# A change to a kernel

A Trainium2 kernel in raw Bass. Each change is traced through the code before it is run; then its result is given, and at the end why.

## The inputs

From the reference program:

~~~python
kernel_name = 'mk_adaln_attn_ffn_d2_seqx_r4_0cb072'
~~~

The reference program's inputs, by name, type and shape:

~~~text
x: float32 [8, 512, 256]
condB_tauraws: float32 [8]
cond_256: float32 [8, 64]
condB_bn2: float32 [8]
cond_1024: float32 [8, 256]
itok_B_0_7: int32 [8]
itok_B_0_6: int32 [8]
L0_cond_tau_ctx: float32 []
L0_cond_Wg: float32 [256, 512]
L0_cond_bg: float32 [256]
L0_cond_Wn1: float32 [64, 256]
L0_cond_bn1: float32 [64]
L0_cond_Wsoma: float32 [256, 256]
L0_cond_bsoma: float32 [256]
L0_cond_Wtemp: float32 [256, 256]
L0_cond_btemp: float32 [256]
L0_cond_Wout: float32 [256, 256]
L0_cond_gamma: float32 [256]
L0_cond_beta: float32 [256]
L0_attn_W_in: float32 [1024, 256]
L0_attn_conv_w: float32 [512, 1, 4]
L0_attn_conv_b: float32 [512]
L0_attn_W_x: float32 [96, 512]
L0_attn_W_dt: float32 [512, 64]
L0_attn_b_dt: float32 [512]
L0_attn_A_raw: float32 [16, 512]
L0_attn_D: float32 [512]
L0_attn_W_out: float32 [256, 512]
L0_cond2_weight: float32 [8, 256, 256]
L0_cond2_bias: float32 [8, 256]
L0_ffn_Wg: float32 [256, 8]
L0_ffn_bg: float32 [8]
L0_ffn_W1: float32 [8, 256, 512]
L0_ffn_b1: float32 [8, 512]
L0_ffn_W2: float32 [8, 512, 256]
L0_ffn_b2: float32 [8, 256]
L1_cond_wi: float32 [1024, 256]
L1_cond_wo: float32 [256, 1024]
L1_cond_common_wi_a: float32 [16, 256]
L1_cond_common_wi_b: float32 [1024, 16]
L1_cond_common_wo_a: float32 [16, 1024]
L1_cond_common_wo_b: float32 [256, 16]
L1_cond_experts_wi_a: float32 [8, 16, 256]
L1_cond_experts_wi_b: float32 [8, 1024, 16]
L1_cond_experts_wo_a: float32 [8, 16, 1024]
L1_cond_experts_wo_b: float32 [8, 256, 16]
L1_attn_Wq: float32 [512, 256]
L1_attn_Wk: float32 [512, 256]
L1_attn_Wv: float32 [2048, 256]
L1_cond2_down_w: float32 [8, 256, 128]
L1_cond2_down_b: float32 [8, 128]
L1_cond2_up_w: float32 [8, 128, 256]
L1_cond2_up_b: float32 [8, 256]
L1_cond2_ln_g: float32 [8, 256]
L1_cond2_ln_b: float32 [8, 256]
L1_ffn_Wg: float32 [256, 32]
L1_ffn_W1: float32 [32, 256, 128]
L1_ffn_W2: float32 [32, 128, 256]
L1_ffn_W3: float32 [32, 256, 128]
L1_ffn_Ws1: float32 [256, 256]
L1_ffn_Ws2: float32 [256, 256]
L1_ffn_Ws3: float32 [256, 256]
~~~

## The kernel

This version passes the check below. Parts that the changes do not touch are left out, as marked.

~~~python
from contextlib import ExitStack
import numpy as np
import concourse.bass as bass
from concourse import mybir
F32 = mybir.dt.float32
BF16 = mybir.dt.bfloat16
I32 = mybir.dt.int32
ALU = mybir.AluOpType
ACT = mybir.ActivationFunctionType
X = mybir.AxisListType.X
P = 128
B = 8
T = 512
TT = T // P
D = 256
DC = D // P
NTR = 8
LINE = 32
GROUP = 4
HN = 64
DI = 512
JI = DI // P
NS = 16
DTR = 64
E0, K0, H0 = 8, 2, 512
# ... lines 26 to 33 left out
N = B * T
# ... lines 35 to 46 left out
        self.E, self.K = experts, chosen
# ... lines 48 to 58 left out
class Chain:
    def __init__(self, eng, sem):
        self.eng, self.sem, self.n = eng, sem, 0
    def step(self, ins):
        ins.then_inc(self.sem, 1)
        self.n += 1
# ... lines 65 to 67 left out
    def link(self, ins):
        self.step(ins)
        self.eng.wait_ge(self.sem, self.n)
def build(nc, a, out):
    with ExitStack() as ctx:
        uses = {}
        def sb(name, shape, dt=F32, scope=ctx):
            uses[name] = uses.get(name, 0) + 1
            return scope.enter_context(nc.sbuf_tensor(f"{name}_{uses[name]}", shape, dt))
# ... lines 77 to 81 left out
        ps = ctx.enter_context(nc.psum_tensor("ps", [P, 8, 512], F32))
        ident = sb("ident", [P, P])
# ... lines 84 to 121 left out
        def make_masks(pool):
# ... lines 123 to 131 left out
            small = dict(allow_small_or_imprecise_dtypes=True)
            pool.iota(off[:, 0:E0], pattern=[[M0.region, E0]], base=-1, channel_multiplier=0, **small).then_inc(masks, 1)
            pool.iota(off[:, E0:], pattern=[[M1.region, E1]], base=-1, channel_multiplier=0, **small).then_inc(masks, 1)
            pool.iota(steps[:, :], pattern=[[P, N // P]], base=0, channel_multiplier=0, **small).then_inc(masks, 1)
            pool.iota(tile_no[:, :], pattern=[[P, -(-M1.tiles // P)]], base=0, channel_multiplier=1, **small).then_inc(masks, 1)
            pool.iota(own[:, :, :], base=0, **pairs, **small).then_inc(masks, 1)
            number_slots(pool, M0).then_inc(masks, 1)
        def clear_scratch(sp):
# ... lines 140 to 142 left out
            for q in range(TT * K0):
                sp.dma_start(M0.pairs[N * K0 + P * q:N * K0 + P * (q + 1), :], zeros[:, 0:D]).then_inc(scratch, 16)
            sp.dma_start(M0.weight[B], zeros[:, 0:TT * K0]).then_inc(scratch, 16)
        def load_first(st):
            def sb(name, shape, dt=F32):
                return st.enter_context(nc.sbuf_tensor("w_" + name, shape, dt))
            Wg = sb("Wg", [P, 4, D])
            Wn1 = sb("Wn1", [P, DC, HN])
            Wn2 = sb("Wn2", [HN, NTR])
            Wsoma = sb("Wsoma", [P, DC, D])
            Wtemp = sb("Wtemp", [P, DC, D])
            WoutC = sb("WoutC", [P, DC, D])
            Win = sb("Win", [P, DC, 2 * DI])
            bin_ = sb("bin", [P, 2 * JI])
            Wxm = sb("Wxm", [P, JI, DTR + 2 * NS])
            Wdt = sb("Wdt", [DTR, DI])
            Wo = sb("Wo", [P, JI, D])
            Wg0 = sb("Wg0", [P, DC, E0])
            bg0 = sb("bg0", [P, E0])
            vec = sb("vec", [P, 11 + 3 * JI])
            cw = sb("cw", [P, JI, 4])
            An = sb("An", [P, JI * GROUP, NS // GROUP])
            tau = sb("tau", [P, NTR + 1])
            alpha = sb("alpha", [P, NTR + 1])
            bn2 = sb("bn2", [1, TT * NTR])
            blend = sb("blend", [P, DC, NTR])
            mix = sb("mix", [P, DC, NTR, P])
            bl1 = sb("bl1", [P, DC])
# ... lines 171 to 176 stand in the diff
            f.first, f.rest = sem("first_weights_loaded"), sem("mixer_weights_loaded")
            f.su, f.exps = sem("setup_step"), sem("setup_exps")
            f.shift, f.scaled = sem("setup_input_shift"), sem("setup_input_scaled")
            f.loads = [(vec, "vec"), (Wn1, "Wn1"), (Wg, "Wg"), (Wn2, "Wn2"), (blend, "blend"), (Wsoma, "Wsoma")]
            f.more = [(WoutC, "Wout"), (cw, "cw"), (Wtemp, "Wtemp"), (Win, "Win"), (Wxm, "Wx"),
                      (Wdt, "Wdt"), (An, "Araw"), (Wo, "Wo"), (Wg0, "Wg0")]
            f.n_first, f.n_rest = 16 * (len(f.loads) + 3), 16 * (len(f.more) + 1)
            f.mixed = 3 + 3 + DC * NTR
            f.averages = f.mixed + 1 + NTR + 1 + 5 + 1
# ... lines 186 to 192 stand in the diff
            for t, name in f.loads:
                sp.dma_start(t[:], a[name]).then_inc(f.first, 16)
# ... lines 195 to 212 left out
        def setup_dve(dve, ch, f, part):
            blend, bl1 = f.blend, f.bl1
            if part == 0:
# ... lines 216 to 219 left out
                dve.tensor_tensor(blend[:, :, :], blend[:, :, :],
                                  bl1[:, :].unsqueeze(2).to_broadcast([P, DC, NTR]), ALU.subtract).then_inc(f.exps, 1)
# ... lines 222 to 277 left out
            def sb(name, shape, dt=F32):
                return st.enter_context(nc.sbuf_tensor("w_" + name, shape, dt))
# ... lines 280 to 308 left out
        r_lg, r_st, r_ex, r_sel, r_cum = (sem("route_" + n) for n in ("logits", "dve_step", "exp", "selected", "counted"))
# ... lines 310 to 330 left out
        c_sg, c_oc, c_sq, c_y = (sem("cond_" + n, stage) for n in ("soma_gated", "out_copied", "out_squared", "ready"))
        c_dve = sem("cond_dve_step", stage)
        m_x, m_dt, m_dl, m_z = (sem("mix_" + n, stage) for n in ("in_product", "dt_bc_product", "delta_product", "gate_product"))
# ... lines 334 to 336 left out
        s_dl = [sem(f"scan_delta_spread_{i}", stage) for i in range(2)]
        s_ul = [sem(f"scan_u_spread_{i}", stage) for i in range(2)]
        m_abs, m_pre, m_exp, m_ln, m_dve = (sem("mix_" + n, stage) for n in ("delta_magnitude", "delta_positive", "delta_exp",
# ... lines 340 to 342 left out
        s_x = sem("scan_x_loaded", stage)
        s_cut = sem("scan_chunks_parted", stage)
# ... lines 345 to 350 left out
        s_y, s_o, s_xm = sem("scan_y_ready", stage), sem("scan_out_product", stage), sem("scan_x_added", stage)
        f_id, f_w, f_y, f_ya = (sem("subject_" + n, stage) for n in ("loaded", "weights", "product", "ready"))
        def product(pe, dst, pairs, done=None):
            for i, (lhsT, rhs) in enumerate(pairs):
                last = pe.matmul(dst, lhsT, rhs, start=(i == 0), stop=(i == len(pairs) - 1))
            if done is not None:
                last.then_inc(done, 1)
        def choose(dve, ch, gate_exp, logits, probs, tmp, srt, small, E, K, k=0):
            def wide(t):
                return t.unsqueeze(2).to_broadcast([P, TT, E])
# ... lines 361 to 367 stand in the diff
            if K == K0:
                ch.step(dve.tensor_reduce(small[:, 1, :], probs, X, ALU.add))
            else:
                ch.link(dve.tensor_reduce(small[:, 1, :], probs, X, ALU.add))
                ch.link(dve.reciprocal(small[:, 1, :], small[:, 1, :]))
                ch.link(dve.tensor_tensor(probs, probs, wide(small[:, 1, :]), ALU.mult))
            for t in range(TT):
                ch.step(dve.max(srt[:, t, :], probs[:, t, :]))
            ch.all_but(0)
            kth = srt[:, :, K - 1:K].to_broadcast([P, TT, E])
# ... lines 378 to 384 stand in the diff
        def send_choice(pool, M, v, i):
# ... lines 386 to 388 left out
        def number_rows(pool, v, i):
            pool.tensor_copy(v.rows[:, i % v.R, :, D:ROW],
                             slot[:, :, i:i + 1].to_broadcast([P, TT, ROW - D])).then_inc(r_id, 1)
        def next_slots(pool, M):
            pool.tensor_scalar(slot[:, :, :], slot[:, :, :], float(T * M.K), None, ALU.add).then_inc(r_sl, 1)
# ... lines 394 to 420 left out
        def finish_choice(dve, ch, tmp, small, E, K):
            ch.link(dve.tensor_scalar(small[:, 2, :], small[:, 2, :], -1.0, float(K), ALU.mult, ALU.add))
            ch.link(dve.tensor_tensor(tmp[:, 2], tmp[:, 2], small[:, 2, :].unsqueeze(2).to_broadcast([P, TT, E]),
                                      ALU.is_le))
            ch.link(dve.tensor_tensor(tmp[:, 1], tmp[:, 1], tmp[:, 2], ALU.mult))
            ch.link(dve.tensor_tensor(tmp[:, 0], tmp[:, 0], tmp[:, 1], ALU.add))
        def route_tensors(M, st, R):
            E, K = M.E, M.K
            v = Tensors()
            v.R = R
            v.pb = sb("pb", [P, TT, E], scope=st)
            v.lg = sb("lg", [P, TT, E], scope=st)
            v.wgt = sb("wgt", [P, TT, E], scope=st)
            v.tmp = sb("tmp", [P, 3, TT, E], scope=st)
            v.chosen = sb("chosen", [P, TT, E], BF16, scope=st)
            v.srt = sb("srt", [P, TT, 8], scope=st)
            v.small = sb("small", [P, 4, TT], scope=st)
# ... lines 438 to 446 left out
        def turn(pe, bank, src, done):
            for t in range(TT):
                for j in range(DC):
                    pe.transpose(ps[:, bank + t // 2, (t % 2) * D + j * P:(t % 2) * D + (j + 1) * P],
                                 src[:, j, t * P:(t + 1) * P], ident[:, :]).then_inc(done, 1)
        def halves(bank):
            return ps[:, bank, :].rearrange("p (t d) -> p t d", t=2)
        def count_choices(pe, M, v, bank, k=0):
            E = M.E
            pe.wait_ge(r_sel, k + 1)
# ... lines 457 to 463 left out
        def select(dve, ch, M, v, bank, bias=None, k=0):
            E, K = M.E, M.K
# ... lines 466 to 473 left out
            dve.tensor_tensor(v.wgt[:, :, :], v.tmp[:, 0], v.pb[:, :, :], ALU.mult).then_inc(r_sel, 1)
# ... lines 475 to 481 left out
        def place_pairs(dve, ch, M, v, bank, limit=False, k=0):
            E, K = M.E, M.K
            base = off[:, 0:E0] if M is M0 else off[:, E0:]
            pb, wgt, tmp, srt, small, pl, pw = v.pb, v.wgt, v.tmp, v.srt, v.small, v.pl, v.pw
            dve.wait_ge(r_cum, k + 1)
            counts = ps[:, bank, 0:TT * E].rearrange("p (t e) -> p t e", t=TT)
            ch.link(dve.tensor_tensor(tmp[:, 1], counts,
                                      carry[:, 0:E].unsqueeze(1).to_broadcast([P, TT, E]), ALU.add))
            ch.step(dve.tensor_tensor(carry[:, 0:E], carry[:, 0:E], ps[:, bank, TT * E:(TT + 1) * E], ALU.add))
            if limit:
                ch.link(dve.tensor_scalar(tmp[:, 2], tmp[:, 1], float(M.cap), None, ALU.is_le))
                ch.link(dve.tensor_tensor(tmp[:, 0], tmp[:, 0], tmp[:, 2], ALU.mult))
                ch.link(dve.tensor_tensor(wgt[:, :, :], wgt[:, :, :], tmp[:, 2], ALU.mult))
# ... lines 495 to 501 stand in the diff
            dve.tensor_scalar(pl[:, :, :], srt[:, :, 0:K], -1.0, float(M.none), ALU.mult, ALU.add).then_inc(r_pl, 1)
            dve.wait_ge(r_pl, (2 + K) * k + 1)
            ch.link(dve.scalar_tensor_tensor(out=pw[:, :, :], in0=pl[:, :, :], scalar=float(M.none),
# ... lines 505 to 514 left out
            for i in range(K):
# ... lines 516 to 518 left out
                dve.tensor_reduce(pw[:, :, i], tmp[:, 2], X, ALU.add).then_inc(r_pl, 1)
                dve.wait_ge(r_pl, (2 + K) * k + i + 3)
        def store_weights(sp, b, M, v, k=0):
# ... lines 522 to 533 left out
        def second_pe(pe, v, part, xb, k=0):
# ... lines 535 to 541 left out
            elif part == 2:
                pe.wait_ge(r_ex, 2 * k + 1)
# ... lines 544 to 555 left out
        def second_act(act, v, part, k=0):
# ... lines 557 to 592 left out
        def second_store(sp, b, v, k=0):
# ... lines 594 to 600 left out
        def subject_bias(act, ys, k=0):
            for j in range(DC):
                act.wait_ge(f_y, DC * k + j + 1)
                act.activation(ys[:, j, :], ps[:, 4 + j, :], ACT.Identity,
                               bias=ws[:, DC * D + j:DC * D + j + 1]).then_inc(f_ya, 1)
# ... lines 606 to 629 left out
        def route_dve(dve, n, v, ch, k=0):
# ... lines 631 to 641 left out
            v.go = sb("go", [P, JI, T], scope=st)
# ... lines 643 to 668 left out
        def mod_product(pe, c, k):
            pe.wait_ge(c_hg, k + 1)
            if k >= 2:
                pe.wait_ge(s_y, JI * (k - 2) + 2)
# ... lines 673 to 678 left out
        def gate_product(pe, c, k, j):
            if j == 0:
# ... lines 681 to 686 stand in the diff
                    + [(Wg[:, DC + i, j * P:(j + 1) * P], c.cx[:, i, :]) for i in range(DC)], c_gate)
        def soma_product(pe, c, k):
            if k:
                pe.wait_ge(m_sz, JI * k)
            for j in range(DC):
                product(pe, ps[:, 4 + j, :], [(Wsoma[:, i, j * P:(j + 1) * P], x[:, i, :]) for i in range(DC)], c_soma)
# ... lines 693 to 749 left out
        def rank_product(pe, m, k):
            pe.wait_ge(m_xs, JI * (k + 1))
            product(pe, ps[0:DTR + 2 * NS, 4, :], [(Wxm[:, i, :], m.xs[:, i, :]) for i in range(JI)], m_dt)
        def delta_product(pe, c, k):
            pe.wait_ge(m_dts, k + 1)
            for j in range(JI):
                product(pe, ps[:, 4 + j, :], [(Wdt[:, j * P:(j + 1) * P], c.dts)], m_dl)
# ... lines 757 to 762 stand in the diff
                    pe.wait_ge(c_wg, DC * min(k + 2, B))
                product(pe, ps[:, z_bank(j), :], [(Win[:, i, DI + j * P:DI + (j + 1) * P], y[:, i, :]) for i in range(DC)], m_z)
        def hidden_ready(act, c, k):
            act.wait_ge(c_h1, k + 1)
            act.activation(c.h1, ps[0:HN, 3, :], ACT.Gelu, bias=bn1[0:HN, :]).then_inc(c_hg, 1)
        def mod_ready(act, k):
# ... lines 769 to 772 left out
            act.activation(modT[:, :, :], modT[:, :, :], ACT.Copy, bias=0.5).then_inc(c_mt, 1)
        def gate_ready(act, c, k, j):
# ... lines 775 to 777 left out
            act.activation(c.wg[:, j, :], ps[:, 3 + 4 * j, :], ACT.Sigmoid, bias=bg[:, j:j + 1]).then_inc(c_wg, 1)
        def soma_ready(act, c, k):
            for j in range(DC):
                act.wait_ge(c_soma, DC * k + j + 1)
                act.activation(c.soma[:, j, :], ps[:, 4 + j, :], ACT.Gelu, bias=bsoma[:, j:j + 1]).then_inc(c_sm, 1)
        def scale_turned(act, c, k, d, h):
# ... lines 784 to 791 left out
            for q in (2 * h, 2 * h + 1):
                act.activation(c.turned[d % 2][:, q, :], ps[:, turn_bank(k, h), q % 2 * D:(q % 2 + 1) * D], ACT.Copy,
                               scale=modT[:, q, d:d + 1]).then_inc(c_tge, 1)
        def copy_ends(act, c, k):
            act.wait_ge(c_part, NTR * (k + 1))
            act.activation(c.ends, ps[0:3 * LINE, 5, 0:D], ACT.Copy).then_inc(c_ends, 1)
        def tempo_ready(act, c, k):
            for j in range(DC):
                act.wait_ge(c_avg, DC * k + j + 1)
                act.activation(c.tempo[:, j, :], ps[:, 6 + j, :], ACT.Copy).then_inc(c_tempo, 1)
        def temporal_gate(act, c, k):
            for j in range(DC):
                act.wait_ge(c_tg, DC * k + j + 1)
                act.activation(c.tg[:, j, :], ps[:, 6 + j, :], ACT.Sigmoid, bias=btemp[:, j:j + 1]).then_inc(c_ts, 1)
        def cond_scale(act, c, k):
            for j in range(DC):
                act.wait_ge(c_out, DC * k + j + 1)
                act.activation(c.oc[:, j, :], ps[:, 6 + j, :], ACT.Copy).then_inc(c_oc, 1)
                act.activation(c.sq[:, j, :], ps[:, 6 + j, :], ACT.Square).then_inc(c_sq, 1)
            act.wait_ge(c_var, k + 1)
            act.activation(c.lnv, ps[:, 6, :], ACT.Ln, bias=epst[:, :]).then_inc(c_lnv, 1)
            act.wait_ge(c_lnv, k + 1)
            act.activation(c.rstd, c.lnv, ACT.Exp, scale=-0.5).then_inc(c_std, 1)
        def in_ready(act, m, k):
            for j in range(JI):
                act.wait_ge(m_x, JI * k + j + 1)
                act.activation(m.xs[:, j, :], ps[:, 4 + j, :], ACT.Identity, bias=bin_[:, j:j + 1]).then_inc(m_tap, 1)
        def conv_ready(act, m, k, j):
            act.wait_ge(m_conv, JI * k + j + 1)
            act.activation(m.xs[:, j, :], ps[:, 4 + j, :], ACT.Silu, bias=convb[:, j:j + 1]).then_inc(m_xs, 1)
        def rank_ready(act, c, k):
# ... lines 823 to 825 left out
            act.activation(c.small, ps[0:DTR + 2 * NS, 4, :], ACT.Copy).then_inc(m_dts, 1)
        def delta_parts(act, c, k):
# ... lines 828 to 838 stand in the diff
                dve.wait_ge(c_y, k)
            for j in range(DC):
                dve.tensor_tensor_scan(c.cx[:, j, :], alpha[:, NTR:NTR + 1].to_broadcast([P, T]), x[:, j, :],
# ... lines 842 to 845 left out
        def soma_gated(dve, c, k):
            dve.wait_ge(c_ts, DC * (k + 1))
            for j in range(DC):
                dve.tensor_tensor(c.sg[:, j, :], c.soma[:, j, :], c.tg[:, j, :], ALU.mult).then_inc(c_sg, 1)
# ... lines 850 to 863 stand in the diff
        def subject_half(pe, b, k, j):
            if j == 0:
                pe.wait_ge(s_xm, DC * (k + 1))
# ... lines 867 to 871 left out
        def subject_ready(act, v, k, j):
            act.wait_ge(f_y, DC * k + j + 1)
            act.activation(v.ys[:, j, :], ps[:, 4, :], ACT.Identity,
                           bias=ws[:, DC * D + j:DC * D + j + 1]).then_inc(f_ya, 1)
# ... lines 876 to 878 left out
        def turn_rows(pe, v, k, h):
            if h == 0:
                pe.wait_ge(r_ex, 2 * k + 1)
            else:
                pe.wait_ge(r_ra, k + 1)
            for t in (2 * h, 2 * h + 1):
                for j in range(DC):
                    pe.transpose(ps[:, 4, t % 2 * D + j * P:t % 2 * D + (j + 1) * P], v.ys[:, j, t * P:(t + 1) * P],
                                 ident[:, :]).then_inc(r_tr, 1)
        def copy_turned(act, v, k, h):
# ... lines 889 to 891 left out
            act.activation(v.rows[:, 0, 2 * h:2 * h + 2, 0:D], halves(4), ACT.Copy).then_inc(r_rd if h else r_ra, 1)
# ... lines 893 to 895 left out
        def route_exps(act, v, k):
            act.wait_ge(r_ex, 2 * k + 1)
            act.activation(v.pb[:, :, :], v.pb[:, :, :], ACT.Exp, scale=1.0 / TEMP).then_inc(r_ex, 1)
        def route_maxima(dve, v, ch, k):
            dve.wait_ge(r_lg, TT * (k + 1))
            logits = ps[:, 4, 0:TT * E0].rearrange("p (t e) -> p t e", t=TT)
            ch.link(dve.tensor_tensor(v.lg[:, :, :], logits, bg0[:, :].unsqueeze(1).to_broadcast([P, TT, E0]), ALU.add))
            ch.link(dve.tensor_reduce(v.small[:, 0, :], v.lg[:, :, :], X, ALU.max))
# ... lines 904 to 913 stand in the diff
            if kc is not None:
# ... lines 915 to 924 left out
        def store_rows_bc(sp, c, k):
            sp.wait_ge(m_dts, k + 1)
            sp.dma_start(bcd[k % 2], c.small[DTR:DTR + 2 * NS, :]).then_inc(m_bst, 16)
        def store_first_group(sp, c, k):
            if k:
                sp.wait_ge(s_dl[1], 16 * GROUP * 2 * k)
                sp.wait_ge(s_ul[1], 16 * GROUP * 2 * k)
# ... lines 932 to 940 left out
        def spread_delta(sp, m, G, ns):
            j = G % JI
            sp.wait_ge(m_st if j else m_st0, 32 * (G // JI + 1))
            if G >= 2:
                sp.wait_ge(s_da, GROUP * GROUP * (G - 1))
            for n in ns:
                sp.dma_start(m.dl[LINE * n:LINE * (n + 1), G % 2], dld[j].rearrange("(q c) t -> c q t", c=LINE)
                             ).then_inc(s_dl[G % 2], 16)
        def spread_u(sp, m, G, ns):
            j = G % JI
            sp.wait_ge(m_st if j else m_st0, 32 * (G // JI + 1))
            if G >= 2:
                sp.wait_ge(s_bm, GROUP * (G - 1))
            for n in ns:
                sp.dma_start(m.u[LINE * n:LINE * (n + 1), G % 2], ud[j].rearrange("(q c) t -> c q t", c=LINE)
                             ).then_inc(s_ul[G % 2], 16)
# ... lines 957 to 983 left out
        def tile_table(dve, M, m):
            E, NT, J = M.E, M.tiles, M.cap // P
# ... lines 986 to 1027 left out
        def route_last(b, loads):
            M = M0
            with ExitStack() as st:
# ... lines 1031 to 1033 left out
                with nc.Block() as block:
                    @block.sync
                    def _(sp):
                        sp.dma_start(x1d[b], xm[:, :, :]).then_inc(r_out, 16)
# ... lines 1038 to 1040 left out
                        sp.wait_ge(M.loaded, 16 * (E0 + len(loads)))
# ... lines 1042 to 1063 left out
        def mixers(m):
            v, c = m.v, m.c
            f.decay, f.last_row, f.spare = c.decay, c.last, c.spare
            last = NS * B
            def behind(b):
# ... lines 1069 to 1074 stand in the diff
                    def load_subject(k):
                        if k:
# ... lines 1077 to 1079 left out
                        sp.dma_start(xm[:, :, :], a["x"][k]).then_inc(s_x, 16)
# ... lines 1081 to 1097 left out
                    for N in (0, 1):
                        spread_row(sp, m, 0, N)
# ... lines 1100 to 1109 stand in the diff
                            N = NS * b + n
                            if n == 13 and kc is not None:
# ... lines 1112 to 1117 left out
                            if n == 14 and kc is not None:
                                store_first_group(sp, c, kc)
                                store_groups(sp, c, kc)
                                spread_delta(sp, m, JI * kc, range(GROUP))
                                spread_u(sp, m, JI * kc, range(GROUP))
# ... lines 1123 to 1131 stand in the diff
                                load_subject(b)
                            if n == 12:
                                load_subject_weights(b)
                            if n == 3 and k is not None:
                                sp.wait_ge(s_xm, DC * (k + 1))
                                sp.dma_start(x1d[k], xm[:, :, :]).then_inc(r_out, 16)
# ... lines 1138 to 1153 left out
                    sp.wait_ge(scratch, (3 + TT * K0) * 16)
                @block.gpsimd
                def _(pool):
                    make_masks(pool)
# ... lines 1158 to 1163 stand in the diff
                @block.tensor
                def _(pe):
                    def add_state(N):
                        pe.wait_ge(s_pd, N + 1)
                        for q in range(GROUP):
# ... lines 1169 to 1171 left out
                    def skip_term(b, j):
                        if j == 0:
                            pe.wait_ge(c_ms, min(b + 2, B))
                        if j == 0 and b:
                            pe.wait_ge(s_y, JI * (b - 1) + 2)
                        if j == 1 and b:
                            pe.wait_ge(s_xm, DC * b)
                        if j == 3:
# ... lines 1180 to 1189 stand in the diff
                            turn_gated(pe, c, kc, d, 0)
                            average(pe, c, kc, d - 1, 0)
# ... lines 1192 to 1269 left out
                        elif n == 13 and ke is not None:
                            gate_product(pe, c, ke, 0)
# ... lines 1272 to 1277 stand in the diff
                            turn_gated(pe, c, ke, 1, 0)
                    pe.wait_ge(masks, MASKS)
# ... lines 1280 to 1298 left out
                    for b in range(B):
                        for n in range(NS):
                            tasks(b, n)
# ... lines 1302 to 1308 stand in the diff
                        G = N // GROUP
                        if N % GROUP == 0:
                            act.wait_ge(s_dl[G % 2], 16 * GROUP * (G // 2 + 1))
                        if N >= 2:
                            act.wait_ge(s_h, N - 1)
                        for q in range(GROUP):
# ... lines 1315 to 1320 stand in the diff
                                act.wait_ge(s_y, JI * (b - 1) + j + 1)
                            act.wait_ge(m_z, JI * b + j + 1)
                            act.activation(m.sz[:, j, :], ps[:, z_bank(j), :], ACT.Silu,
                                           bias=bin_[:, JI + j:JI + j + 1]).then_inc(m_sz, 1)
                    def tasks(b, n):
# ... lines 1326 to 1338 left out
                        elif n == 2:
                            if kc is not None:
# ... lines 1341 to 1346 stand in the diff
                            if k is not None:
                                subject_ready(act, v, k, 0)
# ... lines 1349 to 1415 left out
                        elif n == 13:
# ... lines 1417 to 1421 left out
                                gate_ready(act, c, ke, 1)
# ... lines 1423 to 1428 stand in the diff
                            if ke is not None:
# ... lines 1430 to 1445 left out
                        tasks(-1, n)
# ... lines 1447 to 1452 stand in the diff
                    def into(N):
                        G = N // GROUP
                        dve.wait_ge(s_bl[N % 2], 16 * (N // 2 + 1))
                        if N % GROUP == 0:
                            dve.wait_ge(s_ul[G % 2], 16 * GROUP * (G // 2 + 1))
# ... lines 1458 to 1462 left out
                    def scan(N):
                        dve.wait_ge(s_da, GROUP * (N + 1))
# ... lines 1465 to 1468 left out
                    def out(N):
                        dve.wait_ge(s_h, N + 1)
                        dve.wait_ge(s_cl[N % 2], 16 * (N // 2 + 1))
                        dve.tensor_tensor(m.hs[:, N % 3], m.hs[:, N % 3],
                                          m.cb[:, N % 2, :].unsqueeze(1).to_broadcast([P, GROUP, T]),
                                          ALU.mult).then_inc(s_pd, 1)
                    def gate(b, j):
# ... lines 1476 to 1492 stand in the diff
                            if b >= 0:
# ... lines 1494 to 1499 left out
                            gate(b, 1)
# ... lines 1501 to 1506 stand in the diff
                                gate(b, 2)
# ... lines 1508 to 1517 left out
                    for n in range(NS):
                        if n == 9:
                            setup_dve(dve, su, f, 4)
                        if n == 8:
                            soma_gated(dve, c, 0)
# ... lines 1523 to 1535 stand in the diff
                            if N:
                                out(N - 1)
                            if N + 1 < last:
                                into(N + 1)
# ... lines 1540 to 1546 stand in the diff
            JK = wd.shape[2]
            with ExitStack() as st:
# ... lines 1549 to 1552 left out
                pre = sb("pre", [P, 2, width], scope=st)
# ... lines 1554 to 1586 left out
                with nc.Block() as block:
# ... lines 1588 to 1661 left out
                    def _(dve):
# ... lines 1663 to 1672 left out
                        def finish(t, r, s, e):
# ... lines 1674 to 1677 left out
                            else:
                                ins = dve.tensor_tensor(og[:, s % 4, :], ps[:, 6 + s % 2, 0:D], biases[1][:, e, :], ALU.add)
# ... lines 1680 to 1686 left out
        def combine_second(residual):
            M, H = M1, TT // 2
            with ExitStack() as st:
# ... lines 1690 to 1692 left out
                with nc.Block() as block:
# ... lines 1694 to 1739 left out
                    def _(dve):
# ... lines 1741 to 1749 left out
                        for r in range(B):
                            for k in range(M.K):
                                for t in range(H):
# ... lines 1753 to 1757 left out
                                    ins = dve.scalar_tensor_tensor(out=acc, in0=rg[:, r % GR, t, k * D:(k + 1) * D],
# ... lines 1759 to 1773 left out
        def adapter_pe(pe, v, part, xb, k=0):
# ... lines 1775 to 1786 left out
        def adapter_act(act, v, part, k=0):
# ... lines 1788 to 1807 left out
        def adapter_norm(dve, ch, v, k=0):
# ... lines 1809 to 2189 left out
        def route_second_last(b, loads, load_residual):
            with ExitStack() as st:
# ... lines 2192 to 2197 left out
                with nc.Block() as block:
# ... lines 2199 to 2219 left out
                    def _(act):
# ... lines 2221 to 2226 left out
                        act.wait_ge(r_ex, 1)
                        act.activation(v.pb[:, :, :], v.pb[:, :, :], ACT.Exp).then_inc(r_ex, 1)
# ... lines 2229 to 2269 left out
                        sp.sem_clear(range(head, tail + 1))
        with ExitStack() as st:
# ... lines 2272 to 2278 stand in the diff
            with ExitStack() as st1:
                W0u = sb("W0u", [P, E0, DC, H0], scope=st)
                mixers(mixer_tensors(st1))
                clear_semaphores()
            W0d = sb("W0d", [P, E0, JH, D], scope=st)
# ... lines 2284 to 2297 left out
        q_out, q_mm, q_sum, q_dg = (sem("combine_" + n, stage) for n in ("out_stored", "product", "product_added", "diagonal_ready"))
        l_wi, l_do, l_wo = sem("l_first_weight_ready", stage), sem("l_second_product", stage), sem("l_second_weight_ready", stage)
        q_x, l_id = sem("combine_x_ready", stage), sem("l_subject_loaded", stage)
        q_ld, q_acc, q_tr, q_st = (sem("combine_" + n, stage) for n in ("loaded", "summed", "turned", "step"))
# ... lines 2302 to 2412 left out
~~~

## The check

Each version is built for the chip and then run in the instruction-level simulator with its race detector on. The run must end, and the outputs must be finite and agree with the reference within bounds. A version can fail by a data race, a semaphore race, a deadlock, NaN or inf, wrong values, a read of memory that it has not written, or a refusal by the build. The simulator fills memory that was never written with NaN and refuses most reads of bytes that still belong to an earlier tile.

## Change 1, to the kernel above

~~~diff
--- before.py
+++ after.py
@@ -171,6 +171,7 @@
             Dg = sb("Dg", [P, JI, P])
             Rm = sb("Rm", [P, T - P])
             S4 = sb("S4", [P, LINE])
+            parted = sb("parted", [P, TT, E0])
             modT = sb("modT", [P, TT, NTR])
             Dc = sb("Dc", [P, JI, 4, P])
             f = Tensors()
@@ -186,7 +187,7 @@
             f.steps = f.averages + 2 + 5 * JI + 2 + DC + 1
             f.tau, f.blend, f.bl1, f.cw = tau, blend, bl1, cw
             return (Wg, Wn1, Wn2, Wsoma, Wtemp, WoutC, Win, bin_, Wxm, Wdt, Wo, Wg0, bg0, vec, cw, An, alpha, bn2,
-                    mix, Dg, Dc, Rm, S4, modT, f)
+                    mix, Dg, Dc, Rm, S4, parted, modT, f)
         def load_first_weights(sp, f):
             sp.dma_start(f.tau[:, 0:NTR], a["tau"].partition_broadcast(P)).then_inc(f.first, 16)
             sp.dma_start(f.tau[:, NTR:NTR + 1], a["tau_ctx"].partition_broadcast(P)).then_inc(f.first, 16)
@@ -361,7 +362,7 @@
             ch.link(dve.tensor_reduce(small[:, 0, :], logits, X, ALU.max))
             dve.tensor_tensor(probs, logits, wide(small[:, 0, :]), ALU.subtract).then_inc(gate_exp, 1)
             choose_rest(dve, ch, gate_exp, probs, tmp, srt, small, E, K, k)
-        def choose_rest(dve, ch, gate_exp, probs, tmp, srt, small, E, K, k=0):
+        def choose_rest(dve, ch, gate_exp, probs, tmp, srt, small, E, K, k=0, parted=None):
             def wide(t):
                 return t.unsqueeze(2).to_broadcast([P, TT, E])
             dve.wait_ge(gate_exp, 2 * k + 2)
@@ -378,7 +379,10 @@
             ch.link(dve.tensor_tensor(tmp[:, 0], probs, kth, ALU.is_gt))
             ch.link(dve.tensor_tensor(tmp[:, 1], probs, kth, ALU.is_equal))
             ch.link(dve.tensor_reduce(small[:, 2, :], tmp[:, 0], X, ALU.add))
-            for t in range(TT):
+            if parted is not None:
+                ch.step(dve.tensor_tensor_scan(tmp[:, 2].rearrange("p t e -> p (t e)"), parted[:, :, :].rearrange("p t e -> p (t e)"),
+                                               tmp[:, 1].rearrange("p t e -> p (t e)"), 0.0, ALU.mult, ALU.add))
+            for t in range(TT if parted is None else 0):
                 ch.step(dve.tensor_tensor_scan(tmp[:, 2, t, :], tmp[:, 1, t, :], tmp[:, 1, t, :], 0.0,
                                                ALU.add, ALU.max))
             ch.all_but(0)
@@ -495,7 +499,7 @@
             ch.link(dve.tensor_tensor(tmp[:, 1], tmp[:, 1], base.unsqueeze(1).to_broadcast([P, TT, E]),
                                       ALU.add))
             ch.link(dve.tensor_scalar(tmp[:, 1], tmp[:, 1], -1.0, float(M.none), ALU.mult, ALU.add))
-            ch.link(dve.tensor_tensor(tmp[:, 1], tmp[:, 1], tmp[:, 0], ALU.mult))
+            ch.link(dve.tensor_tensor(tmp[:, 1], tmp[:, 1], tmp[:, 0] if limit else v.chosen[:, :, :], ALU.mult))
             for t in range(TT):
                 ch.step(dve.max(srt[:, t, :], tmp[:, 1, t, :]))
             ch.all_but(0)
@@ -681,6 +685,7 @@
                 pe.wait_ge(c_hg, k + 1)
                 pe.wait_ge(c_ctx, DC * (k + 1))
             elif k:
+                pe.wait_ge(m_abs, JI * k)
                 pe.wait_ge(m_pre, JI * k)
             product(pe, ps[:, 3 + 4 * j, :],
                     [(Wg[:, i, j * P:(j + 1) * P], x[:, i, :]) for i in range(DC)]
@@ -757,6 +762,7 @@
         def z_bank(j):
             return 4 + (j + 2) % JI
         def z_product(pe, k):
+            pe.wait_ge(m_abs, JI * (k + 1))
             pe.wait_ge(m_pre, JI * (k + 1))
             for j in (2, 3, 0, 1):
                 if j == 1:
@@ -828,11 +834,14 @@
             for j in range(JI):
                 act.wait_ge(m_dl, JI * k + j + 1)
                 act.activation(c.ab[:, j, :], ps[:, 4 + j, :], ACT.Abs, bias=bdt[:, j:j + 1]).then_inc(m_abs, 1)
-                act.activation(c.pre[:, j, :], ps[:, 4 + j, :], ACT.Relu, bias=bdt[:, j:j + 1]).then_inc(m_pre, 1)
+                if k:
+                    act.activation(c.pre[:, j, :], ps[:, 4 + j, :], ACT.Relu, bias=bdt[:, j:j + 1]).then_inc(m_pre, 1)
             act.wait_ge(m_abs, JI * (k + 1))
             act.activation(c.ab[:, :, :], c.ab[:, :, :], ACT.Exp, scale=-1.0).then_inc(m_exp, 1)
             act.wait_ge(m_exp, k + 1)
-            act.activation(c.ab[:, :, :], c.ab[:, :, :], ACT.Ln, bias=1.0).then_inc(m_ln, 1)
+            for j in (0, 1) if k == 0 else (0,):
+                part = slice(0, JI) if k else slice(0, 1) if j == 0 else slice(1, JI)
+                act.activation(c.ab[:, part, :], c.ab[:, part, :], ACT.Ln, bias=1.0).then_inc(m_ln, 1)
         def context(dve, c, k):
             dve.wait_ge(c_in, 16 * (k + 1))
             if k:
@@ -850,14 +859,19 @@
         def cond_ready(dve, c, k):
             dve.wait_ge(c_std, k + 1)
             dve.tensor_tensor(y[:, :, :], c.oc, c.rstd.unsqueeze(1).to_broadcast([P, DC, T]), ALU.mult).then_inc(c_y, 1)
+        def first_positive(dve, c):
+            for j in range(JI):
+                dve.wait_ge(m_dl, j + 1)
+                dve.tensor_scalar(c.pre[:, j, :], ps[:, 4 + j, :], bdt[:, j:j + 1], 0.0, ALU.add, ALU.max).then_inc(m_pre, 1)
         def delta_ready(dve, m, c, k):
             dve.wait_ge(m_pre, JI * (k + 1))
-            dve.wait_ge(m_ln, k + 1)
             if k == 0:
+                dve.wait_ge(m_ln, 1)
                 dve.tensor_tensor(c.dl[:, 0, :], c.pre[:, 0, :], c.ab[:, 0, :], ALU.add).then_inc(m_dlr, 1)
                 dve.wait_ge(m_dlr, 1)
                 dve.tensor_tensor(c.u[:, 0, :], c.dl[:, 0, :], m.xs[:, 0, :], ALU.mult).then_inc(m_u, 1)
             j = 1 if k == 0 else 0
+            dve.wait_ge(m_ln, k + 2)
             dve.tensor_tensor(c.dl[:, j:, :], c.pre[:, j:, :], c.ab[:, j:, :], ALU.add).then_inc(m_dlr, 1)
             dve.wait_ge(m_dlr, k + 2)
             dve.tensor_tensor(c.u[:, j:, :], c.dl[:, j:, :], m.xs[:, j:, :], ALU.mult).then_inc(m_u, 1)
@@ -904,10 +918,12 @@
             dve.tensor_tensor(v.pb[:, :, :], v.lg[:, :, :], v.small[:, 0, :].unsqueeze(2).to_broadcast([P, TT, E0]),
                               ALU.subtract).then_inc(r_ex, 1)
         def route_choice(dve, v, ch, k):
-            choose_rest(dve, ch, r_ex, v.pb[:, :, :], v.tmp, v.srt, v.small, E0, K0, k)
-            finish_choice(dve, ch, v.tmp, v.small, E0, K0)
-            ch.link(dve.tensor_copy(v.chosen[:, :, :], v.tmp[:, 0]))
-            dve.tensor_tensor(v.wgt[:, :, :], v.tmp[:, 0], v.pb[:, :, :], ALU.mult).then_inc(r_sel, 1)
+            choose_rest(dve, ch, r_ex, v.pb[:, :, :], v.tmp, v.srt, v.small, E0, K0, k, parted)
+            ch.link(dve.tensor_tensor(v.tmp[:, 2], v.tmp[:, 2], v.small[:, 2, :].unsqueeze(2).to_broadcast([P, TT, E0]), ALU.add))
+            ch.link(dve.scalar_tensor_tensor(out=v.tmp[:, 1], in0=v.tmp[:, 2], scalar=float(K0), in1=v.tmp[:, 1],
+                                             op0=ALU.is_le, op1=ALU.mult))
+            ch.link(dve.tensor_tensor(v.chosen[:, :, :], v.tmp[:, 0], v.tmp[:, 1], ALU.add))
+            dve.tensor_tensor(v.wgt[:, :, :], v.chosen[:, :, :], v.pb[:, :, :], ALU.mult).then_inc(r_sel, 1)
             dve.wait_ge(r_sel, k + 1)
             renormalise(dve, ch, M0, v)
         def route_places(dve, v, ch, kc, k):
@@ -1069,6 +1085,8 @@
                 return b - 1 if 1 <= b < B else None
             def next_up(b, by):
                 return b + by if b + by < B else None
+            def out_bank(k, j):
+                return 5 if k == B - 1 and j else (k + 2 + j) % 3
             with nc.Block() as block:
                 @block.sync
                 def _(sp):
@@ -1100,10 +1118,9 @@
                         spread_row(sp, m, 1, N)
                     store_first_group(sp, c, 0)
                     spread_delta(sp, m, 0, range(GROUP))
-                    spread_u(sp, m, 0, range(GROUP))
+                    sp.wait_ge(s_dl[0], 16 * GROUP)
+                    sp.wait_ge(s_ul[0], 16 * GROUP)
                     store_groups(sp, c, 0)
-                    spread_delta(sp, m, 1, range(GROUP))
-                    spread_u(sp, m, 1, range(GROUP))
                     for b in range(B):
                         k, kc, ke = behind(b), next_up(b, 1), next_up(b, 2)
                         for n in range(NS):
@@ -1123,9 +1140,14 @@
                             if 1 <= N and N + 1 < last:
                                 sp.wait_ge(s_pd, N)
                                 spread_row(sp, m, 1, N + 1)
-                            G = (N + 1) // GROUP + 1
+                            if N == 0:
+                                spread_delta(sp, m, 1, range(GROUP))
+                            if N == 1:
+                                spread_u(sp, m, 1, range(GROUP))
+                            slot_no = N + 2 if N < 12 else N + 1
+                            G = slot_no // GROUP + 1
                             if G % JI and 2 <= G < JI * B:
-                                piece = (N + 1) % GROUP
+                                piece = slot_no % GROUP
                                 spread = spread_delta if piece < 2 else spread_u
                                 spread(sp, m, G, range(piece % 2 * 2, piece % 2 * 2 + 2))
                             if n == 11:
@@ -1158,6 +1180,9 @@
                     pool.memset(Rm[:, :], 0.0).then_inc(s_clear, 1)
                     pool.memset(c.last, 0.0).then_inc(s_clear, 1)
                     pool.memset(m.dA[:, :, :, 0:1], 0.0).then_inc(s_cut, 1)
+                    pool.memset(parted[:, :, :], 1.0).then_inc(s_cut, 1)
+                    pool.wait_ge(s_cut, 2)
+                    pool.memset(parted[:, :, 0:1], 0.0).then_inc(s_cut, 1)
                     for k in range(B - 1):
                         send_rows_in_turn(pool, M0, v, k)
                         pool.wait_ge(M0.listed, 16 * TT * M0.K * (k + 1))
@@ -1180,10 +1205,22 @@
                             pe.wait_ge(s_y, JI * b + 1)
                         pe.matmul(ps[:, (JI * b + j) % 3, :], Dg[:, j, :], m.xs[:, j, :], start=True, stop=False)
                     def out_product(k):
-                        pe.wait_ge(s_y, JI * (k + 1))
+                        pe.wait_ge(s_x, 16 * (k + 1))
+                        if k == B - 1:
+                            pe.wait_ge(s_y, JI * (k + 1) - 1)
+                        else:
+                            pe.wait_ge(s_y, JI * (k + 1))
                         for j in range(DC):
-                            product(pe, ps[:, (k + 2 + j) % 3, :], [(Wo[:, i, j * P:(j + 1) * P], v.go[:, i, :])
-                                                                    for i in range(JI)], s_o)
+                            o = ps[:, out_bank(k, j), :]
+                            pe.matmul(o, ident[:, :], xm[:, j, :], start=True, stop=False)
+                            for i in range(JI - 1):
+                                pe.matmul(o, Wo[:, i, j * P:(j + 1) * P], v.go[:, i, :], start=False, stop=False)
+                            if k < B - 1:
+                                out_last(k, j)
+                    def out_last(k, j):
+                        i = JI - 1
+                        pe.matmul(ps[:, out_bank(k, j), :], Wo[:, i, j * P:(j + 1) * P], v.go[:, i, :],
+                                  start=False, stop=True).then_inc(s_o, 1)
                     def tasks(b, n):
                         k, kc, ke = behind(b), next_up(b, 1), next_up(b, 2)
                         def average_behind(d):
@@ -1272,6 +1309,8 @@
                             gate_product(pe, c, ke, 1)
                         elif n == 14 and kc is not None:
                             z_product(pe, kc)
+                        elif n == 14:
+                            out_product(b)
                         elif n == 15 and ke is not None:
                             turn_gated(pe, c, ke, 0, 0)
                             turn_gated(pe, c, ke, 0, 1)
@@ -1302,7 +1341,9 @@
                             if n:
                                 add_state(NS * b + n - 1)
                     add_state(last - 1)
-                    out_product(B - 1)
+                    pe.wait_ge(s_y, JI * B)
+                    for j in range(DC):
+                        out_last(B - 1, j)
                 @block.scalar
                 def _(act):
                     def decays(N):
@@ -1315,6 +1356,10 @@
                             e = GROUP * (G % JI) + q
                             act.activation(m.dA[:, N % 2, q, 1:T], m.dl[:, G % 2, q, 1:T], ACT.Exp,
                                            scale=An[:, e, N % GROUP:N % GROUP + 1]).then_inc(s_da, 1)
+                    def add_out(k):
+                        for j in range(DC):
+                            act.wait_ge(s_o, DC * k + j + 1)
+                            act.activation(xm[:, j, :], ps[:, out_bank(k, j), :], ACT.Copy).then_inc(s_xm, 1)
                     def gate_of_z(b):
                         for j in range(JI):
                             if b:
@@ -1341,6 +1386,8 @@
                                 soma_ready(act, c, kc)
                                 scale_turned(act, c, kc, 2, 0)
                             decays_ahead()
+                            if k is not None:
+                                add_out(k)
                             if kc is not None:
                                 scale_turned(act, c, kc, 2, 1)
                         elif n == 3:
@@ -1423,6 +1470,7 @@
                             decays_ahead()
                         elif n == 15:
                             if b < 0:
+                                spread_u(act, m, 0, range(GROUP))
                                 act.wait_ge(f.su, f.steps)
                                 decays(0)
                                 decays(1)
@@ -1447,6 +1495,7 @@
                     for b in range(B):
                         for n in range(NS):
                             tasks(b, n)
+                    add_out(B - 1)
                 @block.vector
                 def _(dve):
                     rt = Chain(dve, r_st)
@@ -1476,17 +1525,10 @@
                         dve.wait_ge(s_acc, NS * b + GROUP * (j + 1))
                         dve.wait_ge(m_sz, JI * b + j + 1)
                         dve.tensor_tensor(v.go[:, j, :], ps[:, (JI * b + j) % 3, :], m.sz[:, j, :], ALU.mult).then_inc(s_y, 1)
-                    def add_out(k):
-                        dve.wait_ge(s_x, 16 * (k + 1))
-                        for j in range(DC):
-                            dve.wait_ge(s_o, DC * k + j + 1)
-                            dve.tensor_tensor(xm[:, j, :], xm[:, j, :], ps[:, (k + 2 + j) % 3, :], ALU.add).then_inc(s_xm, 1)
                     def tasks(b, n):
                         k, kc, ke = behind(b), next_up(b, 1), next_up(b, 2)
                         if n == 0 and k is not None:
                             gate(k, JI - 1)
-                        elif n == 2 and k is not None:
-                            add_out(k)
                         elif n == 4 and k is not None:
                             route_maxima(dve, v, rt, k)
                         elif n == 5:
@@ -1501,6 +1543,8 @@
                         elif n == 11 and ke is not None:
                             context(dve, c, ke)
                         elif n == 13:
+                            if kc == 0:
+                                first_positive(dve, c)
                             if kc is not None:
                                 delta_ready(dve, m, c, kc)
                             if b >= 0:
@@ -1523,13 +1567,15 @@
                         if n == 9:
                             cond_ready(dve, c, 0)
                         tasks(-1, n)
-                    dve.wait_ge(s_cut, 1)
+                    dve.wait_ge(s_cut, 3)
                     into(0)
                     for b in range(B):
                         for n in range(NS):
                             N = NS * b + n
+                            if N == 8:
+                                soma_gated(dve, c, 1)
                             scan(N)
-                            if n == 8 and b + 1 < B:
+                            if n == 8 and 0 < b < B - 1:
                                 soma_gated(dve, c, b + 1)
                             if n == 9 and b + 1 < B:
                                 cond_ready(dve, c, b + 1)
@@ -1540,7 +1586,6 @@
                             tasks(b, n)
                     out(last - 1)
                     gate(B - 1, JI - 1)
-                    add_out(B - 1)
         def experts(M, wu, wd, biases=None):
             E, NT = M.E, M.tiles
             width = wu.shape[3]
@@ -2272,7 +2317,7 @@
             ws = sb("ws", [P, DC * D + DC], scope=st)
             xm = sb("xm", [P, DC, T], scope=st)
             (Wg, Wn1, Wn2, Wsoma, Wtemp, WoutC, Win, bin_, Wxm, Wdt, Wo, Wg0, bg0, vec, cw, An, alpha, bn2,
-             mix, Dg, Dc, Rm, S4, modT, f) = load_first(st)
+             mix, Dg, Dc, Rm, S4, parted, modT, f) = load_first(st)
             bg, bsoma, btemp, gamma, beta = (vec[:, DC * i:DC * (i + 1)] for i in range(5))
             bn1 = vec[:, 5 * DC:5 * DC + 1]
             convb, bdt = (vec[:, 5 * DC + 1 + JI * i:5 * DC + 1 + JI * (i + 1)] for i in range(2))
~~~

### Trace

1. Hunks in order.
 - `load_first`: new SBUF tensor `parted` [128, 4, 8] fp32 (128 B per partition), returned and unpacked.
 - `choose_rest`: with `parted`, one scan over 32 elements replaces four.
 - `place_pairs`: without `limit`, the multiplier is `v.chosen`.
 - `gate_product`, `z_product`: added `m_abs` waits.
 - `delta_parts`: Relu only for k > 0; Ln in two parts at k = 0 (`m_ln`).
 - `first_positive` (DVE, banks 4–7, `m_pre`); `delta_ready` waits on `m_ln`.
 - `route_choice`: fused tie handling.
 - `out_bank`; SP order of group spreads; pool writes `parted` (`s_cut` to 3).
 - `out_product` adds `xm` through an identity matmul; `out_last`; for b = 7 it moves to n = 14.
 - `add_out` moves from DVE to ACT; `spread_u` of group 0 moves to ACT; `soma_gated(1)` moves before `scan(8)`.

2. Does the flattened scan count ties correctly? State = parted·state + tie. `parted` is 1 except at e = 0, where it is 0. Ties 0,1,1 give 0,1,2, and the next t starts at its own tie. The old add-then-max form gave the same inclusive count. Both inputs have 32 fp32 elements starting at partition 0. The default `None` leaves `choose` on the old loop.

3. Who writes `parted` first? Pool: the dA memset and the memset to 1.0 bring `s_cut` to 2, `pool.wait_ge(s_cut, 2)` follows, and the zero memset brings it to 3. DVE has `dve.wait_ge(s_cut, 3)` before `into(0)`. Routing needs k = b−1, so its first use is at b = 1. The reads are covered.

4. Tie logic: old tie rank ≤ 2 − greater; new rank + greater ≤ 2, multiplied by tie, then added to `tmp[:, 0]` into BF16 `chosen`. The values are 0 or 1, exact in BF16. Each step is a `ch.link`; the weight multiply reads `chosen` after its link. `tmp[:, 0]` no longer holds chosen ties, and `place_pairs` reads `v.chosen` when `limit` is false. The `route_places` call is left out, so its `limit` is not visible.

5. `m_ln` counts: k = 0 gives 1 then 2; k = 1 gives 3; k = 7 gives 9. `delta_ready` waits for 1 then 2 at k = 0, and k + 2 later: 3 and 9. At k = 0 the first add reads `ab[:, 0]`, written by the first Ln; the remainder waits for the second. They match.

6. `m_pre`: DVE makes 1–4 in `first_positive`; ACT makes 5–8 at k = 1. Could ACT increment early? Its k = 1 work needs `m_dl` ≥ 5, and PE passes `z_product(0)`'s `m_pre` ≥ 4 before that next block's delta product. Each threshold is met by one set of increments.

7. `first_positive` against Abs: ACT waits `m_dl` j+1 and reads `ps[:, 4 + j, :]`; DVE waits the same count and reads the same bank. No line orders the two reads. Neither writes the bank, and the outputs differ (`c.ab`, `c.pre`). The Trainium skill's PSUM page states that ScalarE and VectorE on one bank and quadrant collide even read against read, so on the chip this is a real hazard, and it occurs for j = 0–3 at k = 0. No value depends on the order of the reads. Whether the race detector counts two reads of a bank is not settled by the printed lines, so this stays an open risk.

8. Later PE writes of those banks: `z_product(0)` waits `m_abs` ≥ 4 and `m_pre` ≥ 4. `gate_product(1, j=1)` writes bank 7 after both at 4. Both readers are therefore covered. `bdt` is an fp32 [128, 1] scalar, legal for DVE; add then max with 0 equals Relu with bias.

9. `out_product`, middle k = 3: `s_x` ≥ 64 and `s_y` ≥ 16; banks (5)%3 = 2 and 0. At b = 4 `skip_term` uses bank 16%3 = 1 for j = 0, and bank 2 for j = 1, after `s_xm` ≥ 8. ACT reaches 8 once both output banks are copied. Identity matmul starts the group, three partial products and `out_last` add to it, and `s_o` sits on the last. ACT overwrites `xm[:, j]` only after that; PE may still read the other j. The arithmetic is the same sum.

10. Last k = 7: gates use banks 1, 2, 0, 1. `out_bank` gives 0 and 5. At n = 14 PE waits `s_y` ≥ 31, so gate j = 2 has left bank 0 and bank 1 stays with j = 3. Bank 5 held z for j = 3 (4 + 5%4 = 5). Is that ACT read done, since gate j = 2 waits only `m_sz` 31? PE's preceding `add_state` waits `s_pd`, which follows scans and `s_da` increments of ACT decays late in block 7. ACT's queue is strict FIFO, and the z gates feed gates 0 to 2 earlier in the block; the exact z position is left out. `kc` is None, so `z_product` does not run then. PE finishes with `s_y` ≥ 32 and `out_last` twice: `s_o` reaches 16, matching `add_out(7)`.

11. Waits removed with DVE's `add_out`: `s_x` and `s_o`. `s_x` is now on PE before it reads `xm`. DVE's next write of `v.go[:, 0]` could overtake PE's read of it? `gate(b, 0)` waits `s_acc` ≥ 16b + 4, raised by matmuls behind `out_product` in PE program order; the tensor-engine page has matmuls completing in order. The write is held back. In `mixers`, `subject_half` and the `x1d[k]` store still wait `s_xm`.

12. SP spreads: N = 0 and 1 issue group 1. Slots 4–11 fall at N = 2–9 (groups 2 and 3); slots 12–15 are group 4, skipped. N = 12 gives slot 13, also skipped, and N = 15 gives slot 16. None is lost or repeated. At N = 2, `s_da` ≥ 16 needs decays 0–3, and rows needed for those are issued before the loop.

13. ACT's group-0 `spread_u` waits `m_st0` ≥ 32, from `store_first_group(0)`, which SP issues before blocking on `s_ul[0]` ≥ 64. No cycle is visible there.

14. `soma_gated(1)` before `scan(8)`: needs `c_ts` ≥ 4. If ACT ran `temporal_gate(1)` after a decay waiting on scan 8, a cycle would result. The deciding ACT lines are left out, so nothing printed shows it.

15. Weighing: counts, banks and reads close in the printed lines. The riskiest new access is `first_positive` sharing banks 4–7 with Abs. The `m_abs` and `m_pre` waits close the write hazards, while the read pair remains unordered. If the detector counts such reads, a data race would be met first, at block 0. As neither access writes, a pass is forecast as somewhat more likely.

Verdict before the run: it passes the check (chance of passing: 64 in 100).

### Result

The version failed with a data race.

~~~text
PsumBankConflict: PSUM bank conflict (core 0): Activation READ(ps) and the earlier DVE READ(ps) both use PSUM bank 4, partitions 0-31, and nothing orders them: the earlier instruction is DVE instruction #79 and engine Activation is only synchronized with DVE instructions through #76.
Prior Instruction I-7180 : DVE TensorScalarPtr wait:S[mix_delta_product]>=1 out=[dt.float32@W0u_1_set+5120:[[8192, 128], [1, 512]]] in=[dt.float32@ps_set+2048:[[4096, 128], [1, 512]], dt.float32@w_vec_set+15:[[23, 128], [1, 1]], 0] op0=AluOpType.add reverse0=False op1=AluOpType.max reverse1=False apply_transpose=False is_tensor_scalar_addr=False is_scalar_tensor_tensor=False is_tensor_tensor_scan=False negate_second_output=False  update:S[mix_delta_positive]++1
Current Instruction I-5254 : ACT Activation wait:S[mix_delta_product]>=1 out=[dt.float32@W0u_1_set+3072:[[8192, 128], [1, 512]]] in=[dt.float32@ps_set+2048:[[4096, 128], [1, 512]], dt.float32@w_vec_set+15:[[23, 128], [1, 1]], 1, 0] func=ActivationFunctionType.Abs  update:S[mix_delta_magnitude]++1
~~~

## Trying a fix

Step 7 of the trace already found this: DVE's `first_positive` reads bank 4 (I-7180) and ACT's Abs (I-5254) reads it too, each behind only `mix_delta_product` ≥ 1. The pair repeats for j = 1 to 3, so DVE must await `m_abs` ≥ j + 1 at each bank.

~~~diff
--- before.py
+++ after.py
@@ -862,5 +862,5 @@
         def first_positive(dve, c):
             for j in range(JI):
-                dve.wait_ge(m_dl, j + 1)
+                dve.wait_ge(m_abs, j + 1)
                 dve.tensor_scalar(c.pre[:, j, :], ps[:, 4 + j, :], bdt[:, j:j + 1], 0.0, ALU.add, ALU.max).then_inc(m_pre, 1)
         def delta_ready(dve, m, c, k):
~~~

Each Abs increments `m_abs` after waiting for its delta product, so the new wait orders DVE behind both the PE write and the ACT read. ACT's Abs needs nothing from `first_positive`, so no cycle arises, and PE still waits for both readers before reusing the banks. The remaining risk is a later fault that this one hid, above all in the moved `add_out`, bank 5 at the last row, or `soma_gated(1)`, whose neighbours are partly left out. A pass is more likely. Chance of passing: 76 in 100.

The patched version passed the check.

The run confirms that `m_abs` ≥ j + 1 removes the reported conflict and that no later fault stops the check; the patched version was not run on a chip. The patch cures the fault without surplus order: it replaces the `m_dl` wait, which Abs already meets. It gives up only the overlap of the two reads of one bank; DVE can still work on bank 4 + j beside Abs of the next. The moved `add_out` and `soma_gated(1)` passed only together with the rest.

## Why change 1 failed

The deciding rule is that two engines may not access one PSUM bank and quadrant at once, reads against reads included. The Trainium skill's PSUM page states it, and the check enforces it.

Before the change, Relu followed Abs in ACT's in-order queue, so one engine made both reads.

On a chip the failing version would be harmed if the reads coincide (not run): that page measured `PSUM_COLLISION`, status 1004 and wrong data for colliding ScalarE and VectorE reads.

The trace in hindsight. Step 7 found the pair, quoted the equal waits and cited the rule that reads collide too. It then said "No value depends on the order of the reads". Either order does give the same values, but the PSUM page reports that readers which overlap mostly get wrong data. Step 7 also left open whether the detector counts two reads. The check as printed did not settle that, but the page's rule should have weighed against a pass.

Step 15 repeated the error with "As neither access writes, a pass is forecast". Its opening claim that "counts, banks and reads close in the printed lines" was false for this pair, which the same step calls unordered. The `m_abs` and `m_pre` waits it cited order only later PE writes; they say nothing about Abs against `first_positive`. The patched version leaves those PE waits alone and changes only the wait in front of DVE's read.

To carry over. When a read of a PSUM bank moves from one engine to another, check that it is ordered, for instance by semaphore waits, direct or through a chain, against every access to that bank and quadrant by any other engine, reads included. Two waits on the same producer count do not order the readers.
